# Earlier value projections for the first pair, with the matching reorder on the tensor, scalar and vector queues

A Trainium2 kernel in raw Bass, reviewed for correctness before it was run.

## The reference

~~~python
import numpy as np
import jax
import jax.numpy as jnp
def _softmax(x, axis=-1):
    return jax.nn.softmax(x, axis=axis)
def _gelu(x):
    return jax.nn.gelu(x, approximate=True)
def _silu(x):
    return jax.nn.silu(x)
def _sigmoid(x):
    return jax.nn.sigmoid(x)
def _layernorm(x, axis=-1, eps=1e-05):
    m = jnp.mean(x, axis=axis, keepdims=True)
    v = jnp.var(x, axis=axis, keepdims=True)
    return (x - m) / jnp.sqrt(v + eps)
def _scatter_add(tgt, idx, src, axis=0):
    return tgt.at[idx].add(src)
def _segment_sum(src, seg, n):
    return jax.ops.segment_sum(src, seg, n)
kernel_name = 'mk_vit_tower_d1_tok_img1024_r4_4554fd'
def setup_inputs(seed: int=0):
    np.random.seed(seed)
    _w = jnp.asarray
    def _rec_inputs():
        import jax
        import jax.numpy as jnp
        _rk = jax.random.key(seed)
        x = -0.00011082 + 0.999858 * jax.random.normal(jax.random.fold_in(_rk, 1), (16, 5, 128, 128), jnp.float32)
        return x
    x = _rec_inputs()
    def _L0_tok_setup():
        import jax, jax.numpy as jnp
        import numpy as np
        PATCH = 8
        EPS = 1e-05
        def _patchify(x):
            B, C, H, Wd = x.shape
            p = PATCH
            x = x.reshape(B, C, H // p, p, Wd // p, p)
            x = x.transpose(0, 2, 4, 1, 3, 5)
            return x.reshape(B, H // p * (Wd // p), C * p * p)
        key = jax.random.key(seed)
        k1, k2 = jax.random.split(key)
        B, C, H, W_ = (32, 5, 128, 128)
        in_feat, embed_dim = (C * PATCH * PATCH, 256)
        x = jax.random.normal(k1, (B, C, H, W_), dtype=jnp.float32)
        W = jax.random.normal(k2, (in_feat, embed_dim), dtype=jnp.float32) * (1.0 / np.sqrt(in_feat))
        gamma = jnp.ones((embed_dim,), dtype=jnp.float32)
        return {'x': x, 'W': W, 'gamma': gamma}
    _L0_tok_all = _L0_tok_setup()
    _L0_tok_in = {k: v for k, v in _L0_tok_all.items() if k in ('W', 'gamma')}
    del _L0_tok_all
    def _L0_attn_setup():
        import jax, jax.numpy as jnp
        import numpy as np
        B, S, D_MODEL = (2, 512, 256)
        H, D = (16, 64)
        D_INNER = H * D
        EPS = 1e-05
        key = jax.random.key(seed)
        ks = jax.random.split(key, 10)
        sc = 0.02
        return {'x': jax.random.normal(ks[0], (B, S, D_MODEL), dtype=jnp.float32), 'Wq': jax.random.normal(ks[1], (D_MODEL, D_INNER), dtype=jnp.float32) * sc, 'Wk': jax.random.normal(ks[2], (D_MODEL, D_INNER), dtype=jnp.float32) * sc, 'Wv': jax.random.normal(ks[3], (D_MODEL, D_INNER), dtype=jnp.float32) * sc, 'Wg': jax.random.normal(ks[4], (D_MODEL, D_INNER), dtype=jnp.float32) * sc, 'Wa': jax.random.normal(ks[5], (D_MODEL, H), dtype=jnp.float32) * sc, 'ba': jax.random.normal(ks[6], (H,), dtype=jnp.float32) * sc, 'Wo': jax.random.normal(ks[7], (D_INNER, D_MODEL), dtype=jnp.float32) * sc, 'gn_w': jnp.ones((D_INNER,), dtype=jnp.float32), 'gn_b': jnp.zeros((D_INNER,), dtype=jnp.float32)}
    _L0_attn_all = _L0_attn_setup()
    _L0_attn_in = {k: v for k, v in _L0_attn_all.items() if k in ('Wq', 'Wk', 'Wv', 'Wg', 'Wa', 'ba', 'Wo', 'gn_w', 'gn_b')}
    del _L0_attn_all
    def _L0_ffn_setup():
        import jax, jax.numpy as jnp
        import numpy as np
        EMBED_DIM = 256
        HIDDEN_DIM = 1024
        NUM_EXPERTS = 8
        TOP_K = 2
        key = jax.random.key(seed)
        ks = jax.random.split(key, 4)
        std1 = float(np.sqrt(2.0 / EMBED_DIM))
        std2 = float(np.sqrt(2.0 / HIDDEN_DIM))
        x = jax.random.normal(ks[0], (1, 512, EMBED_DIM), dtype=jnp.float32)
        w_router = jax.random.normal(ks[1], (EMBED_DIM, NUM_EXPERTS), dtype=jnp.float32) * 0.02
        w1 = jax.random.normal(ks[2], (NUM_EXPERTS, EMBED_DIM, HIDDEN_DIM), dtype=jnp.float32) * std1
        b1 = jnp.zeros((NUM_EXPERTS, HIDDEN_DIM), dtype=jnp.float32)
        w2 = jax.random.normal(ks[3], (NUM_EXPERTS, HIDDEN_DIM, EMBED_DIM), dtype=jnp.float32) * std2
        b2 = jnp.zeros((NUM_EXPERTS, EMBED_DIM), dtype=jnp.float32)
        return {'x': x, 'w_router': w_router, 'w1': w1, 'b1': b1, 'w2': w2, 'b2': b2}
    _L0_ffn_all = _L0_ffn_setup()
    _L0_ffn_in = {k: v for k, v in _L0_ffn_all.items() if k in ('w_router', 'w1', 'b1', 'w2', 'b2')}
    del _L0_ffn_all
    return {'x': x, 'L0_tok_W': _L0_tok_in['W'], 'L0_tok_gamma': _L0_tok_in['gamma'], 'L0_attn_Wq': _L0_attn_in['Wq'], 'L0_attn_Wk': _L0_attn_in['Wk'], 'L0_attn_Wv': _L0_attn_in['Wv'], 'L0_attn_Wg': _L0_attn_in['Wg'], 'L0_attn_Wa': _L0_attn_in['Wa'], 'L0_attn_ba': _L0_attn_in['ba'], 'L0_attn_Wo': _L0_attn_in['Wo'], 'L0_attn_gn_w': _L0_attn_in['gn_w'], 'L0_attn_gn_b': _L0_attn_in['gn_b'], 'L0_ffn_w_router': _L0_ffn_in['w_router'], 'L0_ffn_w1': _L0_ffn_in['w1'], 'L0_ffn_b1': _L0_ffn_in['b1'], 'L0_ffn_w2': _L0_ffn_in['w2'], 'L0_ffn_b2': _L0_ffn_in['b2']}
def reference(x, L0_tok_W, L0_tok_gamma, L0_attn_Wq, L0_attn_Wk, L0_attn_Wv, L0_attn_Wg, L0_attn_Wa, L0_attn_ba, L0_attn_Wo, L0_attn_gn_w, L0_attn_gn_b, L0_ffn_w_router, L0_ffn_w1, L0_ffn_b1, L0_ffn_w2, L0_ffn_b2):
    import jax
    import jax.numpy as jnp
    def _L0_tok_ref(x, W, gamma):
        import jax, jax.numpy as jnp
        import numpy as np
        PATCH = 8
        EPS = 1e-05
        def _patchify(x):
            B, C, H, Wd = x.shape
            p = PATCH
            x = x.reshape(B, C, H // p, p, Wd // p, p)
            x = x.transpose(0, 2, 4, 1, 3, 5)
            return x.reshape(B, H // p * (Wd // p), C * p * p)
        tokens = _patchify(x)
        h = jnp.einsum('bnf,fd->bnd', tokens, W)
        mu = jnp.mean(h, axis=-1, keepdims=True)
        var = jnp.mean(jnp.square(h - mu), axis=-1, keepdims=True)
        out = (h - mu) * jax.lax.rsqrt(var + EPS) * gamma
        return out
    def _L0_attn_ref(x, Wq, Wk, Wv, Wg, Wa, ba, Wo, gn_w, gn_b):
        import jax, jax.numpy as jnp
        import numpy as np
        B, S, D_MODEL = (2, 512, 256)
        H, D = (16, 64)
        D_INNER = H * D
        EPS = 1e-05
        b, s, _ = x.shape
        q = jax.nn.silu(jnp.einsum('bsm,md->bsd', x, Wq).reshape(b, s, H, D).transpose(0, 2, 1, 3))
        k = jax.nn.silu(jnp.einsum('bsm,md->bsd', x, Wk).reshape(b, s, H, D).transpose(0, 2, 1, 3))
        v = jnp.einsum('bsm,md->bsd', x, Wv).reshape(b, s, H, D).transpose(0, 2, 1, 3)
        log_alpha = -jax.nn.softplus(jnp.einsum('bsm,mh->bsh', x, Wa) + ba)
        cum = jnp.cumsum(log_alpha, axis=1).transpose(0, 2, 1)
        diff = cum[:, :, :, None] - cum[:, :, None, :]
        causal = jnp.tril(jnp.ones((s, s), dtype=bool))
        decay = jnp.exp(jnp.where(causal, diff, -jnp.inf))
        attn = jnp.einsum('bhid,bhjd->bhij', q, k) * decay
        o = jnp.einsum('bhij,bhjd->bhid', attn, v)
        o = o.transpose(0, 2, 1, 3)
        mean = jnp.mean(o, axis=(1, 3), keepdims=True)
        var = jnp.var(o, axis=(1, 3), keepdims=True)
        o = (o - mean) / jnp.sqrt(var + EPS)
        o = o * gn_w.reshape(H, D) + gn_b.reshape(H, D)
        o = o.reshape(b, s, H * D)
        gate = jax.nn.sigmoid(jnp.einsum('bsm,md->bsd', x, Wg))
        return jnp.einsum('bsd,dm->bsm', o * gate, Wo)
    def _L0_ffn_ref(x, w_router, w1, b1, w2, b2):
        import jax, jax.numpy as jnp
        import numpy as np
        EMBED_DIM = 256
        HIDDEN_DIM = 1024
        NUM_EXPERTS = 8
        TOP_K = 2
        orig_shape = x.shape
        xf = x.reshape(-1, EMBED_DIM)
        logits = xf @ w_router
        probs = jax.nn.softmax(logits, axis=-1)
        topk_w, topk_idx = jax.lax.top_k(probs, TOP_K)
        mask = jax.nn.one_hot(topk_idx, NUM_EXPERTS, dtype=xf.dtype)
        weights = jnp.sum(topk_w[..., None] * mask, axis=1)
        h = jnp.einsum('te,ieh->tih', xf, w1) + b1
        h = jax.nn.gelu(h)
        out = jnp.einsum('tih,ihe->tie', h, w2) + b2
        out = jnp.sum(out * weights[..., None], axis=1)
        return out.reshape(orig_shape)
    h = _L0_tok_ref(x, L0_tok_W, L0_tok_gamma)
    h = h + _L0_attn_ref(_layernorm(h, axis=-1), L0_attn_Wq, L0_attn_Wk, L0_attn_Wv, L0_attn_Wg, L0_attn_Wa, L0_attn_ba, L0_attn_Wo, L0_attn_gn_w, L0_attn_gn_b)
    h = h + _L0_ffn_ref(_layernorm(h, axis=-1), L0_ffn_w_router, L0_ffn_w1, L0_ffn_b1, L0_ffn_w2, L0_ffn_b2)
    return h
_drawn_inputs = setup_inputs
def setup_inputs(seed=0):
    import zlib
    import numpy as np
    out = dict(_drawn_inputs(seed))
    spreads = {'L0_tok_gamma': (1.0, 0.2),
     'L0_attn_gn_w': (1.0, 0.2),
     'L0_attn_gn_b': (0.0, 0.1),
     'L0_ffn_b1': (0.0, 0.355),
     'L0_ffn_b2': (0.0, 0.363)}
    factors = {'L0_attn_ba': 4.91}
    for name, (base, spread) in spreads.items():
        noise = np.random.default_rng([zlib.crc32(name.encode()), seed]).standard_normal(out[name].shape)
        drawn = base * np.exp(spread * noise) if base else spread * noise
        out[name] = jnp.asarray(drawn.astype(out[name].dtype))
    for name, factor in factors.items():
        out[name] = (out[name] * factor).astype(out[name].dtype)
    return out
~~~

## The kernel before

This version passed the check below.

Parts that the change does not touch are left out, as marked.

~~~python
from collections import namedtuple
from contextlib import ExitStack
import numpy as np
import concourse.bass as bass
from concourse import mybir
F32 = mybir.dt.float32
F32R = mybir.dt.float32r
I32 = mybir.dt.int32
U32 = mybir.dt.uint32
ALU = mybir.AluOpType
ACT = mybir.ActivationFunctionType
AX = mybir.AxisListType
P = 128
B = 16
S = 256
NS = S // P
C, PATCH, SIDE = 5, 8, 128
FEAT = C * PATCH * PATCH
KT = FEAT // P
KREM = FEAT - KT * P
E = 256
EC = E // P
H, D = 16, 64
DI = H * D
NP = DI // P
X = 8
HID = 1024
HC = HID // P
TOPK = 2
T = B * S
NPR = B // 2
TP = 2 * NS
GC = NP // 2
RING = 5
EPS = 1e-5
BLK = 256
BS = BLK // P
CAP = T + BLK
NBLK = -(-T // BLK)
NGEL = 4
WQ = 4
YB = (BS + 1) // 2
HB = 4
NF = 4
N1 = 10
NU = 9
N2 = (T * TOPK // P + X - 1 - NU) // 2 - N1
NB = N1 + N2 - NF
NL = NB - NU
NT = N1 + N2 + NU
UB = T // BLK
Blk = namedtuple("Blk", "j par n b r r1 w1n w2n")
NUM, WT, EX = E, E + 1, E + 3
EW = E + 5
LW = S + P
SP2 = 2 * S
def vit_layer(nc, xT, w_tok, gamma, wq, wk, wv, wg, wa, ba, wo, gn_w, gn_b,
# ... lines 58 to 60 left out
    with ExitStack() as ctx:
        def sb(name, shape, dt=F32):
            return ctx.enter_context(nc.sbuf_tensor(name, shape, dt))
        def sem(name):
            return ctx.enter_context(nc.semaphore(name))
        h_d = nc.dram_tensor("h_scratch", (B, P, NS * E), F32).ap()
        cum_d = nc.dram_tensor("cum_scratch", (NPR, 2, H, LW), F32).ap()
        lists_d = nc.dram_tensor("expert_rows", (X * CAP + BLK, EW), F32).ap()
# ... lines 69 to 83 left out
        with nc.sbuf_tensor("big_w", [P, 20480], F32) as big_w:
# ... lines 85 to 102 left out
        with nc.sbuf_tensor("xt_lo", [P, KT + 1, S], F32R) as xt_lo:
            pass
        xt = sb("xt", [P, KT + 1, S])
        with nc.sbuf_tensor("wt_lo", [P, KT + 1, E], F32R) as wt_lo:
# ... lines 107 to 109 left out
        with nc.sbuf_tensor("big_lo", [P, 8192], F32R) as big_lo:
# ... lines 111 to 250 left out
        bank = [ctx.enter_context(nc.psum_tensor(f"bank{i}", [P, 512], F32)) for i in range(8)]
# ... lines 252 to 256 left out
        dec_in0 dec_in1 dec_in2 dec_in3 dec_in4 causal exp_done
        v_ps v_done q_ps k_ps g_ps tq_done tk_done tg_done sq_done sk_done s_ps mult_done o_ps o_done gst_done
        gn1_ps gn_step gt2_done gn2_ps gv_done gr_done yn_done gate_done yh_done yl_done
        wo_ps hb_in h2a_done h2_done h2_out b_st b_ve b_rs b_xn x2_ps x2_done lg_ps lg_done top_done topi_done ntop_done
# ... lines 261 to 266 left out
        M = {n: sem(n) for n in names}
# ... lines 268 to 286 left out
        LAST = NF + NL
# ... lines 288 to 298 left out
        ROUNDS = NU // 2
        SCAT = 16 * NS * TOPK
        EARLY = 5
        SPAN = range(-2, NPR)
        W_ATT = [wq, wv, wk, wg, wo]
        w_parts = [wsp[0], wsp[2], wsp[1], wsp[3], wo_sp]
        PIECES = [(0, 0), (1, 0), (2, 0), (3, 0), (0, 1), (1, 1), (2, 1), (3, 1), (4, 0)]
# ... lines 306 to 668 left out
        def _(act):
# ... lines 670 to 726 left out
            def tanh_g(p, c):
# ... lines 728 to 730 left out
                have(act, "gate_done", 4 * (p - 1) + c // 2 + 1)
                act.activation(tg[:, c, :], bank[2][:, :], ACT.Tanh, scale=0.5).then_inc(M["tg_done"], 1)
            def keep_v(p, i, source):
                t, n = i % TP, i // TP
                act.wait_ge(M["v_ps"], 2 * TP * p + i + 1)
                have(act, "o_ps", 2 * NP * (p - 1) + (2 * GC if n == 0 else 2 * NP))
                if p == 0 and t >= NS and n == 0:
                    act.wait_ge(M["tok_ps"], 2)
                act.activation(v_sb[:, t, n * 512:(n + 1) * 512], bank[source][:, :], ACT.Copy).then_inc(M["v_done"], 1)
            def decay(p, c, u):
                n = 2 * NP * p + 2 * c + u
# ... lines 742 to 788 left out
                    act.wait_ge(M["xe_ps"], EC * k.j + i + 1)
                    act.activation(xe_u[1][:, i, 0:P], bank[i][:, 0:P], ACT.Copy).then_inc(M["xe_lo"], 1)
            def x_hi(k, b_par):
                for i in range(EC):
                    act.wait_ge(M["xe_ps"], EC * k.j + i + 1)
                    act.wait_ge(M["hid_ps"], HC * (k.j - 1))
                    act.activation(xe_sp[b_par][0][:, i, :], bank[i][:, 0:BLK], ACT.Copy).then_inc(M["xe_hi"], 1)
            def w_hi(name, parts, staged, m, n, used, count, q):
                if q == 0:
                    act.wait_ge(M[m], 16 * n)
                    act.wait_ge(M[used], count)
                cols = slice(q * 2048 // WQ, (q + 1) * 2048 // WQ)
                act.activation(parts[0].rearrange("p k n -> p (k n)")[:, cols], staged[:, cols], ACT.Copy).then_inc(M[f"{name}_hi"], 1)
            def active(k, c, target, width):
                act.wait_ge(M["hid_ps"], HC * k.j + c + 1)
                if c == 0:
                    act.wait_ge(M[f"b1_in{k.par}"], 16 * (k.n + 1))
                act.activation(target, bank[hbank[c % HB]][:, 0:width], ACT.Gelu_apprx_tanh, bias=b1_sb[k.par][:, c:c + 1]).then_inc(M["gel_done"], 1)
            def active_early(j, c):
                if j == 0 and c == 0:
                    act.wait_ge(M["s_ps"], 4 * NP * NPR)
                have(act, "y_half" if c < HC // 2 else "y_ps", j)
                active(whole(j), c, gel_u[c], BLK)
            def active_one(k, c):
                act.wait_ge(M["y_ps"], k.j - 1)
                active(k, c, gel_1[c], P)
            def activated(k, c):
                if not isinstance(k.b, int) or HC * k.b + c - NGEL + 1 > 0:
                    act.wait_ge(M["gl_done"], HC * k.b + max(c - NGEL + 1, 0))
                active(k, c, gel[c % NGEL], BLK)
            def hidden_hi(k, c):
                act.wait_ge(M["gel_done"], HC * k.j + c + 1)
                act.wait_ge(M["y_half" if c < HC // 2 else "y_ps"], k.j)
                act.activation(g_sp[0][:, c, :], gel[c % NGEL], ACT.Copy).then_inc(M["gh_done"], 1)
            def last_step(p):
                nxt = pair(p + 1)
                keep_o(p, 6)
                if pair(p + 2) or not nxt:
                    y_hi(p, 0, 0)
                if nxt:
                    tanh_g(p + 1, 0)
                    if not pair(p + 2):
                        y_hi(p, 0, 0)
                    y_hi(p, 0, 1)
                    tanh_q(p + 1, 0)
                    keep_v(p + 1, 0, 2)
                    tanh_k(p + 1, 0)
                    keep_v(p + 1, 1, 2)
                    decay(p + 1, 0, 0)
                    decay(p + 1, 0, 1)
                else:
                    x_early(0)
                    keep_o(p, 7)
                    y_hi(p, 0, 1)
                    active_early(0, 0)
            def step(p, c):
                nxt, post, routed = pair(p + 1), pair(p - 1), pair(p - 2)
                if c == 7:
                    last_step(p)
                    return
                if c > 0:
                    keep_o(p, c - 1)
                elif post:
                    keep_o(p - 1, 7)
                if c == 4 and nxt:
                    keep_xnT(2 * p + 3)
                if c == 6 and post:
                    keep_x2(2 * p - 2)
                if c == 5 and nxt:
                    softplus(p + 1)
                if c == 1 and nxt:
                    patches_hi(2 * p + 3)
                late = c in (1, 3, 5) or (p, c) == (0, 0)
                if not late:
                    decay(p, c + 1, 0)
                tanh_g(p, c + 1)
                if c == 4 and pair(p + 2):
                    patches_hi(2 * p + 4)
                if c in (1, 2) and post:
                    affined(p - 1, 1, c - 1)
                if c == 6:
                    affined(p, 0, 0)
                tanh_q(p, c + 1)
                if c == 0 and p > 0:
                    keep_v(p, 2, 2)
                if c in (1, 2, 3):
                    keep_v(p, {1: 4, 2: 6, 3: 7}[c], 2)
                if c == 3 and post:
                    y_hi(p - 1, 1, 1)
                tanh_k(p, c + 1)
                if p == 0 and c < 3:
                    weight_hi(*((2, 1), (3, 1), (4, 0))[c])
                if c == 0 and p > 0:
                    keep_v(p, 3, 2)
                if c == 1:
                    keep_v(p, 5, 2)
                if c == 6 and nxt:
                    keep_cum(p + 1)
                    xn_hi(p + 1)
                if c == 6 and post:
                    keep_x2(2 * p - 1)
                if c == 1 and nxt:
                    keep_xnT(2 * p + 2)
                if late:
                    decay(p, c + 1, 0)
                decay(p, c + 1, 1)
                if c == 0 and routed:
                    top_exp(2 * p - 4)
                    top_exp(2 * p - 3)
                if c == 2 and post:
                    y_hi(p - 1, 1, 0)
                if c == 3 and nxt:
                    scaled_h(2 * p + 3)
                if c == 6:
                    affined(p, 0, 1)
                if c == 1 and nxt:
                    scaled_h(2 * p + 2)
            weight_hi(0, 0)
            weight_hi(1, 0)
            keep_xnT(0)
            keep_xnT(1)
            xn_hi(0)
            weight_hi(2, 0)
            softplus(0)
            tanh_q(0, 0)
            keep_v(0, 0, 2)
            keep_cum(0)
            weight_hi(3, 0)
            keep_v(0, 1, 3)
            scaled_h(0)
            keep_v(0, 2, 4)
            keep_v(0, 3, 5)
            scaled_h(1)
            tanh_k(0, 0)
            weight_hi(0, 1)
            tanh_g(0, 0)
            weight_hi(1, 1)
            token_weights_hi()
            decay(0, 0, 0)
            decay(0, 0, 1)
            for p in range(NPR):
                for c in range(NP):
                    step(p, c)
            for c in range(1, 5):
                active_early(0, c)
            active_early(0, 5)
            affined(NPR - 1, 1, 0)
            active_early(0, 6)
            affined(NPR - 1, 1, 1)
            active_early(0, 7)
            x_early(1)
            y_hi(NPR - 1, 1, 0)
            y_hi(NPR - 1, 1, 1)
            top_exp(2 * NPR - 4)
            top_exp(2 * NPR - 3)
            for c in range(HC // 2):
                active_early(1, c)
            keep_x2(2 * NPR - 2)
            for c in range(4, HC):
                active_early(1, c)
            x_early(2)
            keep_x2(2 * NPR - 1)
            top_exp(2 * NPR - 2)
            top_exp(2 * NPR - 1)
            for c in range(HC):
                active_early(2, c)
            x_early(3)
            first = whole(NF)
            for c in range(HC):
                active_early(3, c)
                if c == 3:
                    for q in range(WQ):
                        w_hi("w1", w1_sp[0], w1_f[0], "w1_in0", 1, "q_ps", NP * NPR, q)
            act.wait_ge(M["wo_ps"], 4 * NPR)
            x_hi(first, 0)
            for q in range(WQ):
                w_hi("w2", w2_sp[0], w2_f[0], "w2_in0", 1, "y_ps", 2, q)
            def whole_row(k, b_par, nxt):
                activated(k, 0)
                for c in range(HC):
# ... lines 969 to 1016 left out
        def _(pe):
# ... lines 1018 to 1069 left out
            def cum_rows(p):
                pe.wait_ge(M["ncum_done"], 2 * (p + 1))
                pe.transpose(bank[6][0:TP * H, 0:P], ccs[:, :], ident[:, :]).then_inc(M["ct_ps"], 1)
            def values(p, i, target, free, count):
                t, n = i % TP, i // TP
                if p == 0 and i in (0, TP):
# ... lines 1076 to 1104 left out
            def gates(p, c):
                if p == 0 and c in (0, NP // 2):
                    pe.wait_ge(M["ws_lo"], weight_done(3, c // (NP // 2)))
                pe.wait_ge(M["xl_done"], p + 1)
                have(pe, "tg_done", NP * p + c)
                have(pe, "v_done", 2 * TP * p + {0: 0 if p > 0 else 1, 1: 2, 2: 4, 3: 6, 4: 7, 5: 8}.get(c, 0))
                have(pe, "h2a_done", 2 * p if c == 1 else 0)
                project(2, 3, c, "g_ps")
            def scores(p, c, u):
# ... lines 1114 to 1118 left out
                if n == 0:
                    pe.wait_ge(M["v_done"], TP)
                    pe.wait_ge(M["ct_copied"], 1)
                q, k = (x[c % 2][:, u * S:(u + 1) * S] for x in (q_s, k_s))
# ... lines 1123 to 1128 left out
            def weighted(p, c, u):
                n = 4 * (NP * p + c) + 2 * u
                a = dec[n // 2 % RING]
                if u == 0:
                    have(pe, "o_done", NP * p + c)
                    if n == 0:
                        pe.wait_ge(M["mult_done"], 4)
                pe.wait_ge(M["v_done"], 2 * TP * p + (0 if c < GC else TP) + NS * (u + 1))
                for hh in range(2):
                    h = 2 * c + hh
# ... lines 1139 to 1204 left out
                if j == 1:
                    pe.wait_ge(M["mult_done"], 2 * H * NPR)
                turn_rows(whole(j), rows_u[j % 2], BS)
            def hidden_free(k, c):
                done = HC * k.j + c - HB + 1
                if not isinstance(done, int) or done > 0:
                    pe.wait_ge(M["gel_done"], done)
            def early1(j, c):
                if j == 0:
                    if c == 0:
                        pe.wait_ge(M["tg_done"], NP * NPR)
                    if c == 1:
                        pe.wait_ge(M["mult_done"], 2 * H * NPR)
                    if c == 3:
                        pe.wait_ge(M["o_done"], NP * NPR)
                if c == 0:
                    pe.wait_ge(M["xe_lo"], EC * (j + 1))
                    pe.wait_ge(M[f"wf_in{j}"], 32)
                hidden_free(whole(j), c)
                w = wf[j][0].rearrange("p (k n) -> p k n", k=EC)
                for i in range(EC):
                    mm = pe.matmul(bank[hbank[c % HB]][:, 0:BLK], w[:, i, c * P:(c + 1) * P], xe_u[j % 2][:, i, :],
                                   start=(i == 0), stop=(i == EC - 1))
                mm.then_inc(M["hid_ps"], 1)
            def early2(j, c):
                if c == 0:
                    if j == 0:
                        pe.wait_ge(M["h2a_done"], 2 * NPR - 1)
                    have(pe, "y_done", YB * j)
                pe.wait_ge(M["gel_done"], HC * j + c + 1)
                w = wf[j][1].rearrange("p (k n) -> p k n", k=HC)
                for s in range(BS):
                    mm = pe.matmul(bank[6][:, s * E:(s + 1) * E], gel_u[c][:, s * P:(s + 1) * P], w[:, c, :],
                                   start=(c == 0 and s == 0), stop=(c == HC - 1), skip_group_check=True)
                if c == HC // 2 - 1:
                    mm.then_inc(M["y_half"], 1)
                if c == HC - 1:
                    mm.then_inc(M["y_ps"], 1)
            def last_step(p):
                main, nxt = pair(p), pair(p + 1)
                scores(p, 7, 0)
                scores(p, 7, 1)
                if pair(p + 2):
                    tokens(2 * p + 4)
                if pair(p - 1):
                    route(2 * p - 1)
                if p == NPR - 1:
                    turn_first()
                if nxt:
                    gates(p + 1, 0)
                    queries(p + 1, 0)
                    values(p + 1, 0, 2, "tg_done", NP * (p + 1) + 1)
                    keys(p + 1, 0)
                    values(p + 1, 1, 2, "v_done", 2 * TP * (p + 1) + 1)
                    out_proj(p, 0, 0, 7, "lg_done", 2 * p)
                    out_proj(p, 0, 1, 2, "v_done", 2 * TP * (p + 1) + 2)
                weighted(p, 7, 0)
                weighted(p, 7, 1)
                if p == NPR - 1:
                    early1(0, 0)
            def step(p, c):
                nxt, post, routed = pair(p + 1), pair(p - 1), pair(p - 2)
                if c == 7:
                    last_step(p)
                    return
                scores(p, c, 0)
                scores(p, c, 1)
                if c == 2 and nxt:
                    tokens(2 * p + 3)
                gates(p, c + 1)
                if c == 1 and routed:
                    ranks(p - 2, *(("gv_done", 2 * p) if post else ("taken_done", p - 2)))
                if c == 4 and post:
                    out_proj(p - 1, 1, 0, 7, *(("taken_done", p - 1) if routed else ("gv_done", 2 * p)))
                if c == 5:
                    gn_mean(p, 0, "h2_done", 2 * p)
                if c == 6 and nxt:
                    cum(p + 1)
                if c == 6 and post:
                    route(2 * p - 2)
                queries(p, c + 1)
                if c == 0 and post:
                    gn_mean(p - 1, 1, "h2a_done", 2 * p - 1)
                if c == 0 and p > 0:
                    values(p, 2, 2, "tg_done", NP * p + 2)
                if c == 1:
                    values(p, 4, 2, "tg_done", NP * p + 3)
                if c == 2:
                    values(p, 6, 2, "tg_done", NP * p + 4)
                if c == 3:
                    values(p, 7, 2, "tg_done", NP * p + 5)
                if c == 4 and nxt:
                    logits(p + 1)
                if c == 6 and nxt:
                    cum_rows(p + 1)
                keys(p, c + 1)
                if c == 0 and post:
                    gn_var(p - 1, 1)
                if c == 0 and p > 0:
                    values(p, 3, 2, "v_done", 2 * TP * p + 3)
                if c == 1:
                    values(p, 5, 2, "v_done", 2 * TP * p + 5)
                if c == 1 and nxt:
                    turn(2 * p + 2)
                if c == 3 and nxt:
                    turn(2 * p + 3)
                if c == 4 and post:
                    out_proj(p - 1, 1, 1, 7, "h2_done", 2 * p - 1)
                if c == 5:
                    gn_var(p, 0)
                if c == 5 and post:
                    turn2(2 * p - 2, "s1_z", 2 * min(p + 2, NPR) - 1, 6)
                if c == 6 and post:
                    turn2(2 * p - 1, "lg_done", 2 * p - 1)
                weighted(p, c, 0)
                weighted(p, c, 1)
            tokens(0)
            tokens(1)
            pe.wait_ge(M["c_in"], 64)
            pe.wait_ge(M["c_sum"], 32)
            keep_running(2)
            tokens(2)
            keep_running(2)
            turn(0)
            turn(1)
            keep_running(2)
            logits(0)
            queries(0, 0)
            values(0, 0, 2, "s1_xnT", 2)
            cum(0)
            values(0, 1, 3, "s1_xnT", 2)
            cum_rows(0)
            values(0, 2, 4, "s1_xnT", 2)
            values(0, 3, 5, "s1_xnT", 2)
            keys(0, 0)
            gates(0, 0)
            pe.wait_ge(M["g_in"], 16 * 7)
            for p in range(NPR):
                for c in range(NP):
                    step(p, c)
            early1(0, 1)
            early1(0, 2)
            early1(0, 3)
            gn_mean(NPR - 1, 1, "lg_done", 2 * NPR - 2)
            early1(0, 4)
            gn_var(NPR - 1, 1)
            early1(0, 5)
            out_proj(NPR - 1, 0, 0, 6, "s1_xnT", B)
            early1(0, 6)
            out_proj(NPR - 1, 0, 1, 7, "gv_done", 2 * NPR)
            early1(0, 7)
            turn_early(1)
            early2(0, 0)
            early2(0, 1)
            ranks(NPR - 2, "h2a_done", 2 * NPR)
            early2(0, 2)
            early2(0, 3)
            early1(1, 0)
            early1(1, 1)
            out_proj(NPR - 1, 1, 0, 7, "taken_done", NPR - 1)
            early1(1, 2)
            early1(1, 3)
            out_proj(NPR - 1, 1, 1, 7, "h2_done", 2 * NPR - 1)
            for c in range(4, HC):
                early2(0, c)
            turn2(2 * NPR - 2, "h2_done", 2 * NPR)
            early1(1, 4)
            early1(1, 5)
            route(2 * NPR - 2)
            early1(1, 6)
            early1(1, 7)
            turn_early(2)
            early2(1, 0)
            turn2(2 * NPR - 1, "lg_done", 2 * NPR - 1)
            early2(1, 1)
            route(2 * NPR - 1)
            early2(1, 2)
            early2(1, 3)
            for c in range(4):
                early1(2, c)
            ranks(NPR - 1, "lg_done", 2 * NPR)
            for c in range(4, HC):
                early2(1, c)
            for c in range(4, HC):
                early1(2, c)
            turn_early(3)
# ... lines 1391 to 1496 left out
        def _(dve):
            def embed(n):
                dve.wait_ge(M["tok_ps"], n + 1)
                have(dve, "h_out", 16 * n if n > 1 else 0)
# ... lines 1501 to 1554 left out
            def xn_lo(p):
                dve.wait_ge(M["xh_done"], p + 1)
                dve.tensor_tensor(xn_sp[1][:, :, :].rearrange("p k n -> p (k n)"), xs[:, :, :].rearrange("p k n -> p (k n)"),
                                  f32(xn_sp[0][:, :, :].rearrange("p k n -> p (k n)")), ALU.subtract).then_inc(M["xl_done"], 1)
            def weight_lo(i, h):
                dve.wait_ge(M["ws_hi"], weight_done(i, h))
                hi, lo = (piece(i, h, part.rearrange("p k n -> p (k n)")) for part in w_parts[i])
# ... lines 1562 to 1611 left out
            def gated(p, g, j):
                cs = slice(GC * g + 2 * j, GC * g + 2 * j + 2)
                dve.wait_ge(M["yn_done"], 4 * GC * p + 2 * GC * g + 4 * (j + 1))
                dve.wait_ge(M["tg_done"], NP * p + GC * g + 2 * j + 2)
                dve.scalar_tensor_tensor(out=osb[:, cs, :], in0=tg[:, cs, :], scalar=1.0, in1=osb[:, cs, :],
                                         op0=ALU.add, op1=ALU.mult).then_inc(M["gate_done"], 1)
# ... lines 1618 to 1823 left out
                cols = slice(q * 2048 // WQ, (q + 1) * 2048 // WQ)
                hi, lo = (part.rearrange("p k n -> p (k n)")[:, cols] for part in parts)
                dve.tensor_tensor(lo, staged[:, cols], f32(hi), ALU.subtract).then_inc(M[f"{name}_lo"], 1)
            def x_lo(k, b_par):
                for i in range(EC):
                    dve.wait_ge(M["xe_hi"], EC * k.b + i + 1)
                    dve.tensor_tensor(xe_sp[b_par][1][:, i, :], bank[i][:, 0:BLK], f32(xe_sp[b_par][0][:, i, :]), ALU.subtract).then_inc(M["xe_lo"], 1)
            def hidden_lo(k, c):
                dve.wait_ge(M["gh_done"], HC * k.b + c + 1)
                dve.tensor_tensor(g_sp[1][:, c, :], gel[c % NGEL], f32(g_sp[0][:, c, :]), ALU.subtract).then_inc(M["gl_done"], 1)
            def last_step(p):
                nxt, post = pair(p + 1), pair(p - 1)
                if nxt:
                    xn_lo(p + 1)
                decayed(p, 7, 0)
                decayed(p, 7, 1)
                gated(p, 0, 1)
                if post:
                    keep_logits(2 * p - 1)
                head_stats(p, 6)
                y_lo(p, 0, 0)
                if nxt:
                    silu_q(p + 1, 0)
                    y_lo(p, 0, 1)
                    silu_k(p + 1, 0)
                    first_half(p, 0)
                    first_half(p, 1)
                    if post:
                        choose(2 * p - 2)
                else:
                    head_stats(p, 7)
                    y_lo(p, 0, 1)
            def step(p, c):
                nxt, post, routed = pair(p + 1), pair(p - 1), pair(p - 2)
                if c == 7:
                    last_step(p)
                    return
                if c == 5 and post:
                    residual(2 * p - 1)
                decayed(p, c, 0)
                decayed(p, c, 1)
                if c == 1 and post:
                    affine_steps(p - 1, 1)
                if c == 6:
                    affine_steps(p, 0)
                if c > 0:
                    head_stats(p, c - 1)
                elif post:
                    head_stats(p - 1, 7)
                    spread(p - 1, 1)
                if c == 3 and post:
                    gated(p - 1, 1, 1)
                if c == 5:
                    spread(p, 0)
                    if post:
                        normed(2 * p - 2)
                if c == 6 and nxt:
                    running_sums(p + 1)
                if c == 6 and post:
                    normed(2 * p - 1)
                    keep_logits(2 * p - 2)
                if c == 1 and nxt and p > 0:
                    patches_lo(2 * p + 3)
                if c == 2 and nxt:
                    embed(2 * p + 3)
                if c == 4 and post:
                    residual(2 * p - 2)
                silu_q(p, c + 1)
                if (p, c) == (0, 2):
                    weight_lo(3, 1)
                if c == 4 and pair(p + 2):
                    patches_lo(2 * p + 4)
                if c == 0 and routed:
                    choose(2 * p - 3)
                if c == 1 and nxt:
                    embed_norm(2 * p + 2)
                if c == 2 and routed:
                    place(p - 2, 0)
                if c == 3 and nxt:
                    embed_norm(2 * p + 3)
                if c == 3 and p == NPR - 1:
                    first_tables()
                if (p, c) == (0, 1):
                    token_weights_lo()
                silu_k(p, c + 1)
                if (p, c) == (0, 0):
                    weight_lo(1, 1)
                if (p, c) == (0, 1):
                    patches_lo(3)
                    weight_lo(2, 1)
                if c == 0:
                    if post:
                        affine(2 * p - 1)
                    if nxt and p > 0:
                        embed(2 * p + 2)
                    if p == NPR - 1:
                        first_counts()
                if c == 1:
                    if post:
                        gated(p - 1, 1, 0)
                    if routed:
                        keep_ranks(p - 2)
                        weigh(p - 2)
                if c == 2 and routed:
                    place(p - 2, 1)
                if c == 3 and post:
                    y_lo(p - 1, 1, 0)
                    y_lo(p - 1, 1, 1)
                if c == 4:
                    if nxt:
                        decay_logits(p + 1)
                    else:
                        first_places()
                if c == 5:
                    affine(2 * p)
                    if nxt:
                        log_decay(p + 1)
                if c == 6:
                    gated(p, 0, 0)
            dve.memset(dec[0][:, 0, :], 0.0).then_inc(M["zeroed"], 1)
            dve.memset(taken[:, :], 0.0).then_inc(M["gnh"], 1)
            dve.wait_ge(M["c_in"], 64)
            embed(0)
            embed(1)
            embed_norm(0)
            embed_norm(1)
            weight_lo(0, 0)
            weight_lo(1, 0)
            xn_lo(0)
            decay_logits(0)
            weight_lo(2, 0)
            log_decay(0)
            running_sums(0)
            silu_q(0, 0)
            weight_lo(3, 0)
            silu_k(0, 0)
            weight_lo(0, 1)
            embed(2)
            dve.wait_ge(M["g_in"], 16 * 7)
            dve.tensor_scalar(gnwh[:, :], gnw[:, :], 0.5, None, ALU.mult).then_inc(M["gnh"], 1)
            dve.tensor_scalar(gnbh[:, :], gnb[:, :], 0.5, None, ALU.mult).then_inc(M["gnh"], 1)
            dve.wait_ge(M["gnh"], 3)
            for p in range(NPR):
                for c in range(NP):
                    step(p, c)
                    if p == 0 and c == 2:
                        weight_lo(4, 0)
            p = NPR - 1
            spread(p, 1)
            affine(2 * p + 1)
            choose(2 * p - 2)
            affine_steps(p, 1)
            choose(2 * p - 1)
            first_half(p, 0)
            gated(p, 1, 0)
            first_half(p, 1)
            gated(p, 1, 1)
            y_lo(p, 1, 0)
            keep_ranks(p - 1)
            y_lo(p, 1, 1)
            weigh(p - 1)
            place(p - 1, 0)
            place(p - 1, 1)
            row_tails(whole(0), rows_u[0], BS)
            residual(2 * p)
            residual(2 * p + 1)
            normed(2 * p)
            normed(2 * p + 1)
            keep_y(whole(0), BS)
            keep_logits(2 * p)
            choose(2 * p)
            keep_logits(2 * p + 1)
            choose(2 * p + 1)
            weigh(p)
            row_tails(whole(1), rows_u[1], BS)
            keep_ranks(p)
            place(p, 0)
            place(p, 1)
            keep_y(whole(1), BS)
            last_tables()
            row_tails(whole(2), rows_u[0], BS)
            keep_y(whole(2), BS)
            row_tails(whole(3), rows_u[1], BS)
            for q in range(WQ):
                w_lo("w1", w1_sp[0], w1_f[0], 0, q)
            x_lo(whole(NF), 0)
            for q in range(WQ):
                w_lo("w2", w2_sp[0], w2_f[0], 0, q)
            def whole_row(k, b_par, before, nxt):
                for c in range(HC):
                    hidden_lo(k, c)
                    if c < WQ:
                        w_lo("w1", w1_sp[1 - b_par], w1_f[nxt.par], k.b + 1, c)
                    if c >= HC - WQ:
                        w_lo("w2", w2_sp[1 - b_par], w2_f[nxt.par], k.b + 1, c - (HC - WQ))
                    if c == 2:
                        keep_y(before, BS)
                    if c == 3:
                        x_lo(nxt, 1 - b_par)
                    if c == 4:
                        row_tails(k, rows_f[k.par], BS)
            def mixed_row(k, b_par, before, pieces, last):
                for c in range(HC):
                    hidden_lo(k, c)
                    if c >= HC - WQ and not last:
                        w_lo("w1", w1_sp[1 - b_par], w1_stage[1 - b_par], k.b + 1, c - (HC - WQ))
                    if c == 2:
                        keep_y(before, pieces)
                    if c == 3:
                        row_tails(k, rows_f[0], BS)
            def one_row(k, b_par, before, after):
                keep_y(before, BS)
                if after is not None:
                    x_lo(after, b_par)
                row_tails(k, rows_f[1], 1)
                if after is not None:
                    for q in range(WQ):
                        w_lo("w2", w2_sp[b_par], w2_f[0], after.b, q)
            def earlier(k):
                return k._replace(j=k.j - 1, par=1 - k.par, n=k.n - 1, r1=k.r1 - 2)
            with dve.Fori(NF // 2, LAST // 2 - 1) as q:
                k0, k1 = two_whole(q)
                whole_row(k0, 0, earlier(k0), k1)
# ... lines 2047 to 2066 left out
_INS = ['x', 'L0_tok_W', 'L0_tok_gamma', 'L0_attn_Wq', 'L0_attn_Wk', 'L0_attn_Wv', 'L0_attn_Wg', 'L0_attn_Wa',
        'L0_attn_ba', 'L0_attn_Wo', 'L0_attn_gn_w', 'L0_attn_gn_b', 'L0_ffn_w_router', 'L0_ffn_w1', 'L0_ffn_b1',
        'L0_ffn_w2', 'L0_ffn_b2']
def constants():
# ... lines 2071 to 2076 left out
    return {
# ... lines 2078 to 2082 left out
        "c_iota": np.tile(n.astype(np.float32), (P, 1)),
        "c_first": np.concatenate([np.tile((np.arange(N1) + 1) * BLK, X), (n[None, :] <= n[:, None]).reshape(-1),
                                   np.repeat(np.arange(N1), X)]).astype(np.float32).reshape(1, -1),
        "c_then": np.concatenate([np.tile(np.arange(UB) * BLK + P, X), (n[None, :] <= n[:, None]).reshape(-1),
# ... lines 2087 to 2098 left out
def kernel(**inputs):
# ... lines 2100 to 2103 left out
    for name, a in {**laid_out(inputs), **constants()}.items():
        arrays[f"in_{name}"] = a
        args.append(nc.dram_tensor(f"in_{name}", a.shape, mybir.dt.from_np(a.dtype), kind="ExternalInput").ap())
    out = nc.dram_tensor("out_0", (B, S, E), F32, kind="ExternalOutput").ap()
# ... lines 2108 to 2111 left out
~~~

## The change

In the first pair of images, value pieces 4 and 5 move from step (0, 1) to step (0, 0), so that the tensor engine has more work while the first decay and softplus chain drains. The scalar engine copies them out right after the second value-weight half could be ready. To make that half ready in time, the vector engine runs `weight_lo(1, 1)` in the prologue, and `embed(2)` moves into step (0, 0), where the other pairs already have their `embed`. Later pairs keep their old order.

~~~diff
--- before.py
+++ after.py
@@ -870,18 +870,21 @@
                     affined(p, 0, 0)
                 tanh_q(p, c + 1)
                 if c == 0 and p > 0:
                     keep_v(p, 2, 2)
-                if c in (1, 2, 3):
+                if c in (1, 2, 3) and (p, c) != (0, 1):
                     keep_v(p, {1: 4, 2: 6, 3: 7}[c], 2)
                 if c == 3 and post:
                     y_hi(p - 1, 1, 1)
                 tanh_k(p, c + 1)
                 if p == 0 and c < 3:
                     weight_hi(*((2, 1), (3, 1), (4, 0))[c])
                 if c == 0 and p > 0:
                     keep_v(p, 3, 2)
-                if c == 1:
+                if (p, c) == (0, 0):
+                    keep_v(p, 4, 2)
+                    keep_v(p, 5, 2)
+                if c == 1 and p > 0:
                     keep_v(p, 5, 2)
                 if c == 6 and nxt:
                     keep_cum(p + 1)
                     xn_hi(p + 1)
@@ -1286,9 +1289,9 @@
                 if c == 0 and post:
                     gn_mean(p - 1, 1, "h2a_done", 2 * p - 1)
                 if c == 0 and p > 0:
                     values(p, 2, 2, "tg_done", NP * p + 2)
-                if c == 1:
+                if c == 1 and p > 0:
                     values(p, 4, 2, "tg_done", NP * p + 3)
                 if c == 2:
                     values(p, 6, 2, "tg_done", NP * p + 4)
                 if c == 3:
@@ -1297,13 +1300,16 @@
                     logits(p + 1)
                 if c == 6 and nxt:
                     cum_rows(p + 1)
                 keys(p, c + 1)
+                if (p, c) == (0, 0):
+                    values(p, 4, 2, "tg_done", 2)
+                    values(p, 5, 2, "v_done", 5)
                 if c == 0 and post:
                     gn_var(p - 1, 1)
                 if c == 0 and p > 0:
                     values(p, 3, 2, "v_done", 2 * TP * p + 3)
-                if c == 1:
+                if c == 1 and p > 0:
                     values(p, 5, 2, "v_done", 2 * TP * p + 5)
                 if c == 1 and nxt:
                     turn(2 * p + 2)
                 if c == 3 and nxt:
@@ -1905,17 +1911,15 @@
                     first_tables()
                 if (p, c) == (0, 1):
                     token_weights_lo()
                 silu_k(p, c + 1)
-                if (p, c) == (0, 0):
-                    weight_lo(1, 1)
                 if (p, c) == (0, 1):
                     patches_lo(3)
                     weight_lo(2, 1)
                 if c == 0:
                     if post:
                         affine(2 * p - 1)
-                    if nxt and p > 0:
+                    if nxt:
                         embed(2 * p + 2)
                     if p == NPR - 1:
                         first_counts()
                 if c == 1:
@@ -1957,9 +1961,9 @@
             silu_q(0, 0)
             weight_lo(3, 0)
             silu_k(0, 0)
             weight_lo(0, 1)
-            embed(2)
+            weight_lo(1, 1)
             dve.wait_ge(M["g_in"], 16 * 7)
             dve.tensor_scalar(gnwh[:, :], gnw[:, :], 0.5, None, ALU.mult).then_inc(M["gnh"], 1)
             dve.tensor_scalar(gnbh[:, :], gnb[:, :], 0.5, None, ALU.mult).then_inc(M["gnh"], 1)
             dve.wait_ge(M["gnh"], 3)
~~~

## The check

The check is the build for the chip, then a run in the instruction-level simulator with its race detector on. The run must end, and the outputs must be finite and agree with the reference within bounds. The ways it can end:

A. it passes
B. a data race: two accesses to the same memory (SBUF, PSUM or DRAM) that nothing orders, a PSUM bank conflict among them
C. a semaphore race: a wait that different increments can meet, or an increment or clear that is not ordered with a wait and can change what the wait sees
D. deadlock or hang: instructions wait on each other for ever, whether the build finds the cycle, the simulator stops, or the run times out
E. NaN or inf turns up in an output or on the way
F. wrong values: finite, but they differ from the reference by more than the check allows
G. a read of memory that was never written or still holds another tile's data, or an access out of bounds
H. the build refuses the kernel: no space, an operand or instruction that the hardware rules do not allow, or a check of the builder such as low-precision accumulation
I. the chip stops the program with an error

## The review, before the run

**Order of the value pieces and their weights.** `values(0, 4, ...)` needs the low part of weight piece (1, 1). `weight_lo(1, 1)` now follows `weight_lo(0, 1)` in the vector prologue. The `weight_lo` order is still that of `PIECES`, so the `ws_lo` counts keep their meaning. `weight_hi(1, 1)` is already in the scalar prologue, behind `tanh_g(0, 0)`. That needs `gates(0, 0)`, which needs `weight_done(3, 0)`, and the vector engine has produced that one earlier. No cycle is found.

**Deadlock in step (0, 0).** The tensor engine runs scores, `gates(0, 1)`, `queries(0, 1)`, `keys(0, 1)`, values 4, values 5, then weighted. The scalar engine runs `tanh_g`, `tanh_q`, `tanh_k`, `weight_hi(2, 1)`, `keep_v(0, 4, 2)`, `keep_v(0, 5, 2)`, then both decays. Values 5 waits `v_done` 5, met by `keep_v(0, 4, 2)`, and `keep_v(0, 5, 2)` waits `v_ps` 6. The chain closes. The `o_ps` threshold in `keep_v` is 0 for p = 0, n = 1, so it blocks nothing.

**Counts of `v_ps` and `v_done`.** Pair 0 still makes pieces 0 to 7 once each and in order on both engines. The guards `(p, c) != (0, 1)` and `c == 1 and p > 0` remove the old places, so each semaphore still gains 8 per pair.

**Bank 2, entering.** `gates`, values 4 and values 5 all write bank 2. `values(p, 4, 2, "tg_done", 2)` waits for `tanh_g(0, 1)`, the reader of `gates(0, 1)`. `values(p, 5, 2, "v_done", 5)` waits for the copy of piece 4. Both are right.

**Bank 2, leaving.** The next writer is `gates(0, 2)` in step (0, 1). Its guard is `{0: 0 if p > 0 else 1, 1: 2, 2: 4, 3: 6, 4: 7, 5: 8}`, so it waits for `v_done` 4. That fitted the old schedule, where only pieces 0 to 3 were out before it, and it still fits p > 0.

In pair 0, piece 5 is now the last occupant, so the threshold would have to be 6. By then the tensor engine has seen only `v_done` 5, from values 5. The other waits in `gates` are `tg_done` 2 and `xl_done` 1, both met before `keep_v(0, 5, 2)`.

**A second path that could order it.**
- Between values 5 and `gates(0, 2)` the tensor queue holds `weighted(0, 0, 0/1)` and `scores(0, 1, 0/1)`.
- `weighted` waits `v_done` 2 and 4, and `mult_done` 4. The multiplies for c = 0 use decays from the scalar prologue.
- `scores(0, 1, ...)` consumes q and k of c = 1. Those go back to `tanh_q(0, 1)` and `tanh_k(0, 1)`, which stand before `keep_v(0, 5, 2)` on the scalar queue.
- The first scalar results after that copy are `decay(0, 1, ...)`. They feed `decayed(0, 1, ...)`, which comes after these scores.

In the code shown nothing carries completion of `keep_v(0, 5, 2)` to `gates(0, 2)`. The write is unordered with the scalar read of `bank[2]`. The Trainium skill's PSUM page says a tensor write and a scalar read on one bank and quadrant are not arbitrated and raise a collision error. In time the copy probably finishes first, behind several matmuls, but a race detector judges order, not likely timing.

**`embed(2)` moved later.** It keeps its place before `embed_norm(2)` in step (0, 1) and before `embed(3)`. Its `tok_ps` 3 and `h_out` 32 waits are reachable. Step (0, 0) on the tensor engine reuses only banks that the prologue already wrote before the old `embed(2)`. This appears safe.

**SBUF of `v_sb`.** Pieces 4 and 5 write t = 0, 1 and columns 512 to 1023. The scalar queue has already passed `tok_ps` 2 at piece 2. `weighted` reads that half only from c = 4, behind `TP + NS * (u + 1)`.

**Numerics and shapes.** No operand, dtype or formula changes.

**Least trusted place.** The `v_done` table in `gates` at p = 0, c = 2. The bodies of `project` and part of `scores` are not shown and are places where a closing wait could hide.

Chances: A 15%, B 76%, C 2%, D 3%, E 0.5%, F 1.5%, G 1%, H 0.5%, I 0.5%.

Forecast: B.

## The result

The version failed with a data race.

~~~text
PsumBankConflict: PSUM bank conflict (core 0): PE WRITE(bank2) and the earlier Activation READ(bank2) both use PSUM bank 2, partitions 0-31, and nothing orders them: the earlier instruction is Activation instruction #46 and engine PE is only synchronized with Activation instructions through #45. Two engines may not access one 2048-byte PSUM bank within the same 32-partition quadrant at the same time, reads included and whether or not their bytes overlap (here partitions 0-127 on Activation and 0-127 on PE): the bank is one single-ported RAM per partition and the hardware does not arbitrate. On trn2 the NEFF runs to completion and NRT reports TRAINIUM_NC_ERROR_TYPE_PSUM_COLLISION (NRT_EXEC_COMPLETED_WITH_ERR, code 1004), a colliding read can return corrupted data and a colliding Activation or DVE write is mostly dropped; measured for every pairing of a PE write, an Activation read or write and a DVE read or write in one block, clean across quadrants and across banks. Order the two with a semaphore wait, or put them on different banks. (neuron-cc's scheduler fences such pairs, in a pass concourse does not run; Tile serializes the accesses to each PSUM bank.)
Prior Instruction I-3773 : ACT Activation wait:S[v_ps]>=6 out=[dt.float32@mid_f_set+1536:[[4096, 128], [1, 512]]] in=[dt.float32@bank2_set:[[512, 128], [1, 512]], 0, 1, 0] func=ActivationFunctionType.Copy  update:S[v_done]++1
Current Instruction I-7407 :  PE Matmult wait:S[v_done]>=4 out=[dt.float32@bank2_set:[[512, 128], [1, 512]]] in=[dt.float32r@xn_sp0_set:[[1024, 128], [1, 512]], dt.float32r@big_r_set+12544:[[20480, 128], [1, 128]]] start_tensor_calc=True stop_tensor_calc=False tile_size=(128, 128) tile_position=(0, 0) 
~~~

## The repair

A later version passed the same check. Against the failing version:

~~~diff
--- before.py
+++ after.py
@@ -1104,19 +1104,19 @@
                 have(pe, "sk_done", NP * p + c)
                 if (p, c) != (0, 1):
                     have(pe, "mult_done", 4 * (NP * p + c - 1) + 4)
                 project(1, 1, c, "k_ps")
             def gates(p, c):
                 if p == 0 and c in (0, NP // 2):
                     pe.wait_ge(M["ws_lo"], weight_done(3, c // (NP // 2)))
                 pe.wait_ge(M["xl_done"], p + 1)
                 have(pe, "tg_done", NP * p + c)
-                have(pe, "v_done", 2 * TP * p + {0: 0 if p > 0 else 1, 1: 2, 2: 4, 3: 6, 4: 7, 5: 8}.get(c, 0))
+                have(pe, "v_done", 2 * TP * p + {0: 0 if p > 0 else 1, 1: 2, 2: 4 if p > 0 else 6, 3: 6, 4: 7, 5: 8}.get(c, 0))
                 have(pe, "h2a_done", 2 * p if c == 1 else 0)
                 project(2, 3, c, "g_ps")
             def scores(p, c, u):
                 n = 4 * (NP * p + c) + 2 * u
                 pe.wait_ge(M["sq_done"], NP * p + c + 1)
                 pe.wait_ge(M["sk_done"], NP * p + c + 1)
                 if u == 0:
                     have(pe, "mult_done", n)
                 if n == 0:
~~~

## Why

The fault lies in a guard that the change did not edit. In `gates` the tensor engine waits for copies of value pieces with `have(pe, "v_done", 2 * TP * p + {0: 0 if p > 0 else 1, 1: 2, 2: 4, 3: 6, 4: 7, 5: 8}.get(c, 0))`. Each entry is the number of copies that `gates` waits for before it writes bank 2, so the table encodes a schedule.

In the old schedule, values 4 and 5 of pair 0 ran in step (0, 1), after `gates(0, 2)`. Pieces 0 to 3 were the only ones before it, and 4 was enough. The new lines `values(p, 4, 2, "tg_done", 2)` and `values(p, 5, 2, "v_done", 5)` run in step (0, 0). Piece 5 is therefore the last occupant of bank 2 before `gates(0, 2)`, and its copy is the sixth increment of `v_done`.

The two reported instructions can be counted out.
- The Activation instruction has `wait:S[v_ps]>=6`. In `keep_v` the wait is `2 * TP * p + i + 1`, which is 6 for p = 0, i = 5. TP is 4, so t = 1 and n = 1, and the output starts at 1 * 1024 + 512 = 1536 in `v_sb`, which agrees with the printed `mid_f_set+1536`. It is `keep_v(0, 5, 2)`.
- The matmul has `wait:S[v_done]>=4` and writes 512 columns of bank 2, starting a group. That is the first matmul of `gates(0, 2)`.

A wait for 4 adds nothing, because values 5 had already waited for 5. That earlier wait covers `keep_v(0, 4, 2)`, the scalar copy just before the reported one in code order. This fits "only synchronized with Activation instructions through #45".

Nothing else carries the sixth copy across. Between values 5 and `gates(0, 2)` the tensor queue has `weighted(0, 0, 0)`, `weighted(0, 0, 1)`, `scores(0, 1, 0)` and `scores(0, 1, 1)`. The scores wait for `sq_done` and `sk_done` of 2, which go back to `tanh_q(0, 1)` and `tanh_k(0, 1)`, both ahead of the copy on the scalar queue. `weighted(0, 0, 0)` and `scores(0, 1, 0)` wait for `mult_done` of 4, whose multiplies use `decay(0, 0, 0)` and `decay(0, 0, 1)` from the prologue, and the `weighted` calls wait for `v_done` of 2 and 4. The decays behind the copy feed only later multiplies.

The repair changes one entry, `2: 4 if p > 0 else 6`. In pair 0 the matmul now waits for the increment carried by the copy of piece 5 itself. That is a real ordering and so a cure. It adds no cycle: the copy needs `v_ps` 6, from values 5, which precedes `gates(0, 2)` on the tensor queue.

For p > 0, values 4 and 5 stay in step 1, so 4 remains right. Entry 3 needs no change: among the `gates` and `values` calls of pair 0, `gates(0, 3)` now follows `gates(0, 2)` in bank 2, and its `tg_done` wait of 3 covers that reader.

The moves of `weight_lo(1, 1)` and `embed(2)` are untouched by the repair and are not the fault. The evidence does not settle how far apart the two accesses were in time.

## On a chip

It can do harm on a chip: the Trainium skill's PSUM page says a tensor write and a ScalarE read on one bank and quadrant at the same time are not arbitrated, raise `PSUM_COLLISION` (status 1004) and can give the reader wrong data, here in `v_sb`. A matmul that lands before the copy reads would also overwrite value piece 5. Whether the two would actually overlap is not shown, since four groups of tensor work stand between values 5 and `gates(0, 2)`.

## The review in hindsight

The review was right, and it named the pair of instructions the tool reported. The deciding step was to ask who occupies bank 2 last before each untouched writer: "In pair 0, piece 5 is now the last occupant, so the threshold would have to be 6." It then searched for a second path through `scores` and `weighted` and closed it with the order of the scalar queue. Its 6 is the number the repair uses.

One small flaw stands elsewhere. For `embed(2)` it said that step (0, 0) on the tensor engine "reuses only banks that the prologue already wrote". It quoted no line for the bank that `tokens(2)` uses. The claim did no damage, because the repaired version keeps that move and passes.

## What to carry to other kernels

When a producer moves earlier on a shared PSUM bank, list the bank's occupants again in the new queue order and recompute the wait of the next writer, even where the diff does not touch it. A table of thresholds indexed by step is a copy of the old schedule; check each entry against the last accesses to the bank before it, on every engine. A wait whose value an earlier wait on the same semaphore and the same queue already reached orders nothing new, unless the semaphore was cleared or lowered in between.
